# A change to a kernel

A Trainium2 kernel in raw Bass. Each change is traced through the code before it is run; then its result is given, and at the end why.

## The inputs

The reference program's inputs, by name, type and shape:

~~~text
x: float32 [8, 512, 512]
condB_theta: float32 [8]
condB_phi: float32 [8]
condB_t: float32 [8]
condB_safetyscore: float32 [8]
condB_gatescore: float32 [8]
L1_cond_W1: float32 [128, 512]
L1_cond_b1: float32 [512]
L1_cond_W2: float32 [512, 512]
L1_cond_b2: float32 [512]
L1_cond_Wsc: float32 [512, 512]
L1_cond_bsc: float32 [512]
L1_cond_Wsh: float32 [512, 512]
L1_cond_bsh: float32 [512]
L1_cond_gamma: float32 [512, 512]
L1_cond_beta: float32 [512, 512]
L1_cond_W_in: float32 [512, 512]
L1_cond_b_in: float32 [512]
L1_cond_W_out: float32 [512, 512]
L1_cond_b_out: float32 [512]
L2_cond_U: float32 [512, 32]
L2_cond_V: float32 [512, 32]
L2_cond_safety_bias: float32 [512]
L2_cond_gate_w1: float32 [128, 512]
L2_cond_gate_b1: float32 [128]
L2_cond_gate_w2: float32 [1, 128]
L2_cond_gate_b2: float32 [1]
L2_cond_resp_w: float32 [512, 32]
L2_cond_resp_b: float32 [512]
L3_cond_Wq: float32 [512, 512]
L3_cond_bq: float32 [512]
L3_cond_Wk: float32 [512, 512]
L3_cond_bk: float32 [512]
L3_cond_Wv: float32 [512, 512]
L3_cond_bv: float32 [512]
L3_cond_Wo: float32 [512, 512]
L3_cond_bo: float32 [512]
L3_cond_W1: float32 [512, 2048]
L3_cond_b1: float32 [2048]
L3_cond_W2: float32 [2048, 512]
L3_cond_b2: float32 [512]
L3_cond_gamma1: float32 [512]
L3_cond_beta1: float32 [512]
L3_cond_gamma2: float32 [512]
L3_cond_beta2: float32 [512]
~~~

## The kernel

This version passes the check below. Parts that the changes do not touch are left out, as marked.

~~~python
import itertools
from contextlib import ExitStack
import numpy as np
import concourse.bass as bass
import concourse.mybir as mybir
from concourse.alu_op_type import AluOpType as ALU
F32 = mybir.dt.float32
F32R = mybir.dt.float32r
ACT = mybir.ActivationFunctionType
P = 128
B, S, D = 8, 512, 512
J = D // P
T = S // P
H, DH = 16, 32
HG = P // DH
G = H // HG
R = 32
FF = 2048
M = FF // P
PAIRS = B // 2
LN_EPS = 1e-5
GS_EPS = 1e-8
MASKED = -1e30
INV_SQRT_DH = float(1.0 / np.sqrt(DH))
TWO_PI = 2.0 * np.pi
TWO_PI_1 = 6.28125
TWO_PI_2 = float(np.float32(np.round((TWO_PI - TWO_PI_1) * 2.0**21) / 2.0**21))
TWO_PI_3 = float(TWO_PI - TWO_PI_1 - TWO_PI_2)
ROUND = 12582912.0
SIN_MAX = 3.1415925
SMALLS = [
    ("t", B), ("theta", B), ("phi", B), ("safety", B), ("gate", B), ("freq", 1),
    ("quarter", 5 * B), ("half_pi", 5 * B), ("t_b1", J), ("t_b2", J), ("b_sc", J), ("b_sh", J),
    ("b_in", J), ("b_out", J), ("gate_b1", 1), ("gate_w2", 1), ("gate_b2", 1), ("safety_bias", J),
    ("resp_b", J), ("bq", G), ("bk", G), ("bv", G), ("bo", J), ("b1", M), ("b2", J),
    ("gamma1", J), ("beta1", J), ("gamma2", J), ("beta2", J),
]
SMALL_AT, _n = {}, 0
for _name, _width in SMALLS:
    SMALL_AT[_name] = (_n, _width)
    _n += _width
N_SMALLS = _n
CT, ST_, NST, CP, SP_, NSP, SCALE, SHIFT = 0, 1, 2, 3, 4, 5, 6, 6 + J
N_PA = 6 + 2 * J
STRENGTH, GATE, GATE_1, GB2 = 0, 1, 2, 3
N_PB = 3 + J
def small(smalls, name, col=None):
    at, width = SMALL_AT[name]
    return smalls[:, at:at + width] if col is None else smalls[:, at + col:at + col + 1]
def aligned(address):
    return -(-address // 32) * 32
def sample_at(ap, b):
    return ap[bass.ds(b, 1), :, :, :].rearrange("b p j t -> (b p) j t")
def three_pass(pe, out, hi_lo_pairs, start=True, stop=True):
    n = len(hi_lo_pairs)
    for k, (w_hi, w_lo, x_hi, x_lo) in enumerate(hi_lo_pairs):
        pe.matmul(out, w_hi, x_hi, start=start and k == 0, stop=False)
        pe.matmul(out, w_hi, x_lo, start=False, stop=False)
        last = pe.matmul(out, w_lo, x_hi, start=False, stop=stop and k == n - 1)
    return last
def wait_apart(eng, sem, value, waited):
    eng.wait_ge(sem, value)
    eng.sem_inc(waited, 1)
SEQ = [(0, 0)] + [block for b in range(B) for block in ([(0, b + 1)] if b + 1 < B else []) + [(1, b)]]
AT = {block: n for n, block in enumerate(SEQ)}
XSLOTS, ZSLOTS, HSLOTS, PSLOTS = 4, 3, 3, 6
QKV_HI, QKV_LO = (0, 2, 5), (1, 3, 4)
MEAN_OF = 1.0 / (S * D)
STATS = ([[(1, 0, 0), (1, 1, 3)], [(2, 0, 0), (2, 1, 3), (3, 0, 5), (3, 1, 7)]]
         + [[(n + 2, 0, (0, 4)[n % 2]), (n + 2, 1, (3, 7)[n % 2])] for n in range(2, 2 * B - 3)]
         + [[], [(2 * B - 1, 0, 0), (2 * B - 1, 1, 3)], []])
def modulation_phase(nc, io, keep, psum):
    smalls, ident, pa = keep["smalls"], keep["ident"], keep["pa"]
    with ExitStack() as ctx:
        def sb(name, shape, dt=F32):
            return ctx.enter_context(nc.sbuf_tensor("a_" + name, shape, dt))
        def sem(name):
            return nc.alloc_semaphore("a_" + name)
        flat = lambda a: a.rearrange("p j s -> p (j s)")
        x = [keep["samples"][:, 0, :, :], keep["samples"][:, 1, :, :], keep["tokens"][:], keep["result"][:]]
        z = [sb(f"z{n}", [P, J, S])[:] for n in range(ZSLOTS)]
        z2 = z[2]
        third = sb("hl", [P, 2 * J, S], F32R)
        hi, lo = ([a[:, J * part:J * (part + 1), :] for a in (keep["normed"], keep["stack"][0], third)] for part in range(2))
        angle, turns, sines = sb("angle", [P, 5 * B]), sb("turns", [P, 5 * B]), sb("sines", [P, 5 * B])
        wt1 = keep["raw"][:, 5, 2, :].rearrange("p (j k) -> p j k", j=J)
        junk = flat(keep["raw"][:, 5, 0:2, :]).bitcast(mybir.dt.bfloat16)
        wt2, wsc, wsh = (keep["raw"][:, n, :, :].rearrange("p j (a k) -> p j a k", a=J) for n in range(3))
        h1, h2, pick = sb("h1", [P, J, DH]), sb("h2", [P, J, DH]), sb("pick", [P, B])
        spread_out = [z2[:, n, :] for n in range(3)]
        raw_in, raw_out = keep["raw"][:, 3, :, :], keep["raw"][:, 4, :, :]
        w_hi = [keep["w_in_hi"], keep["w_out_hi"]]
        w_lo = [keep["w_in_lo"], keep["w_out_lo"]]
        whole = lambda w: w[:].rearrange("p j a k -> p (j a k)") if not isinstance(w, bass.AP) else w.rearrange("p j a k -> p (j a k)")
        to_nmean, to_var = (keep["raw"][:, 5, 3, n * P:(n + 1) * P] for n in range(2))
        sums, ssq = sb("sums", [P, 2 * B, J]), sb("ssq", [P, 2 * B])
        nmean, var, inv = sb("nmean", [P, 2 * B]), sb("var", [P, 2 * B]), sb("inv", [P, 2 * B])
        eps = sb("eps", [P, 1])
        gs_x, gs_gram, gs_inv = keep["gs_x"], keep["gs_gram"], keep["gs_inv"]
        gs_a, gs_t = keep["gs_state"][:, 0, :], keep["gs_state"][:, 1, :]
        gs_half, root, norm = sb("gs_half", [2 * R, 1]), sb("gs_root", [2 * R, 1]), sb("gs_norm", [2 * R, 1])
        row, square, excess, cut_a, cut_t = sb("gs_row", [2 * R, R]), *(sb("gs_" + n, [2 * R, 1]) for n in ("square", "excess", "cut_a", "cut_t"))
        small_ld, uv_ld = sem("small_ld"), sem("uv_ld")
        tw_ld = [sem(f"tw_ld{n}") for n in range(4)]
        win_ld, wout_ld, gamma_ld, beta_ld = sem("win_ld"), sem("wout_ld"), sem("gamma_ld"), sem("beta_ld")
        x_ld, stored = ([sem(f"{n}{s}") for s in range(XSLOTS)] for n in ("x_ld", "stored"))
        ident_made, consts_made = sem("ident_made"), sem("consts_made")
        angles, mlp_act = sem("angles"), sem("mlp_act")
        t_full, h2_set, pa_made = sem("t_full"), sem("h2_set"), sem("pa_made")
        out_act, out_dve = sem("out_act"), sem("out_dve")
        w_hi_set, w_lo_set = sem("w_hi_set"), sem("w_lo_set")
        cross, rotated = sem("cross"), sem("rotated")
        mean_full, nmean_set, squared, var_full, inv_set = (sem(n) for n in ("mean_full", "nmean_set", "squared", "var_full", "inv_set"))
        centred, shifted, silu, hi_set = sem("centred"), sem("shifted"), sem("silu"), sem("hi_set")
        lo_set, var_set = sem("lo_set"), sem("var_set")
        product, biased, result = sem("product"), sem("biased"), sem("result")
        gs_full, gs_set, gs_row, gs_root, gs_norms, gs_chain, gs_t_made = (
            sem("gs_" + n) for n in ("full", "set", "row", "root", "norms", "chain", "t_made"))
        bank = lambda u: psum[:, u % PSLOTS, :]
        stat_bank, gs_bank = psum[:, 6, :], psum[:, 7, :]
        t_bank = lambda k: psum[:, 2 + k, :]
        def freed(eng, u):
            st, b = SEQ[u // J]
            eng.wait_ge((biased, result)[st], J * b + u % J + 1)
        block = ctx.enter_context(nc.Block())
        @block.sync
        def _(sp):
            sp.dma_start(smalls[:], io["smalls"]).then_inc(small_ld, 16)
            sp.dma_start(gs_x[:], io["uv"]).then_inc(uv_ld, 16)
            sp.dma_start(wt1, io["t_w1"]).then_inc(tw_ld[0], 16)
            sp.dma_start(x[0], sample_at(io["x"], 0)).then_inc(x_ld[0], 16)
            sp.dma_start(wt2, io["t_w2"]).then_inc(tw_ld[1], 16)
            sp.dma_start(wsc, io["w_sc"]).then_inc(tw_ld[2], 16)
            sp.dma_start(wsh, io["w_sh"]).then_inc(tw_ld[3], 16)
            sp.dma_start(keep["gamma_t"][:], io["gamma_t"]).then_inc(gamma_ld, 16)
            sp.dma_start(keep["beta_t"][:], io["beta_t"]).then_inc(beta_ld, 16)
            sp.dma_start(raw_in, io["w_in"]).then_inc(win_ld, 16)
            sp.dma_start(x[1], sample_at(io["x"], 1)).then_inc(x_ld[1], 16)
            sp.dma_start(raw_out, io["w_out"]).then_inc(wout_ld, 16)
            for b in (2, 3):
                sp.dma_start(x[b], sample_at(io["x"], b)).then_inc(x_ld[b], 16)
            sp.wait_ge(t_full, 5)
            sp.wait_ge(w_lo_set, 2)
            for n, w in enumerate(("wq", "wk", "wv")):
                sp.dma_start(keep["raw"][:, QKV_LO[n], :, :], io[w]).then_inc(keep["w_ld"][n], 16)
            for b in range(B):
                s = b % XSLOTS
                sp.wait_ge(result, J * (b + 1))
                sp.dma_start(sample_at(io["x1"], b), x[s]).then_inc(stored[s], 16)
                if b + XSLOTS < B:
                    sp.wait_ge(stored[s], 16)
                    sp.dma_start(x[s], sample_at(io["x"], b + XSLOTS)).then_inc(x_ld[s], 16)
            for s in range(XSLOTS):
                sp.wait_ge(stored[s], 16 * (B // XSLOTS))
        @block.gpsimd
        def _(pool):
            pool.memset(to_nmean, -MEAN_OF).then_inc(consts_made, 1)
            pool.memset(to_var, MEAN_OF).then_inc(consts_made, 1)
            pool.memset(eps[:], LN_EPS / MEAN_OF / P).then_inc(consts_made, 1)
            pool.memset(h1[:], 0.0)
            pool.memset(h2[:], 0.0).then_inc(consts_made, 1)
            pool.memset(gs_half[:], 0.5).then_inc(gs_t_made, 1)
            def gs_length(i):
                pool.wait_ge(gs_row, i + 1)
                pool.tensor_tensor(root[:], row[:, i:i + 1], gs_half[:], ALU.pow).then_inc(gs_root, 1)
                pool.wait_ge(gs_root, i + 1)
                pool.tensor_scalar(norm[:], root[:], GS_EPS, None, ALU.add).then_inc(gs_norms, 1)
            def deviation(n):
                pool.wait_ge(var_set, n + 1)
                pool.tensor_tensor(inv[:, n:n + 1], var[:, n:n + 1], keep["minus_half"][:, 0:1], ALU.pow).then_inc(inv_set, 1)
            pool.memset(ident[:], 0.0).then_inc(ident_made, 1)
            pool.memset(keep["minus_half"][:], -0.5).then_inc(consts_made, 1)
            pool.wait_ge(consts_made, 5)
            pool.wait_ge(ident_made, 1)
            pool.affine_select(out=ident[:], in_=ident[:], compare_op=ALU.not_equal, fill=1.0, base=0,
                               pattern=[[-1, P]], channel_multiplier=1).then_inc(ident_made, 1)
            pool.wait_ge(ident_made, 2)
            pool.tensor_tensor(pick[:], ident[:, 0:B], ident[:, DH:DH + B], ALU.add).then_inc(ident_made, 1)
            for j in (2, 3):
                pool.wait_ge(ident_made, j + 1)
                pool.tensor_tensor(pick[:], pick[:], ident[:, j * DH:j * DH + B], ALU.add).then_inc(ident_made, 1)
            pool.wait_ge(ident_made, 5)
            pool.tensor_tensor(gs_t, ident[0:2 * R, 0:R], ident[0:2 * R, R:2 * R], ALU.add).then_inc(gs_t_made, 1)
            pool.wait_ge(gs_t_made, 2)
            left = iter(range(R))
            def gs_lengths(count=1):
                for i in itertools.islice(left, count):
                    gs_length(i)
            deviation(0)
            deviation(1)
            gs_lengths()
            for k in range(B + 1):
                first, second = AT.get((1, k)), AT.get((0, k + 2))
                if first is not None:
                    gs_lengths()
                    deviation(first)
                gs_lengths(3 if k else 1)
                if second is not None:
                    deviation(second)
                gs_lengths(1 if k else 0)
        @block.vector
        def _(dve):
            done, left = [0], iter(range(R))
            def chain(ins):
                done[0] += 1
                ins.then_inc(angles, 1)
                dve.wait_ge(angles, done[0])
            def gs_first():
                dve.wait_ge(gs_full, 1)
                dve.tensor_copy(gs_gram[:], gs_bank[0:2 * R, 0:R])
                dve.tensor_copy(gs_a, gs_bank[0:2 * R, 0:R]).then_inc(gs_set, 1)
                dve.wait_ge(gs_t_made, 2)
                gs_row_of(0)
            def gs_row_of(i):
                dve.wait_ge(gs_set, 2 * i + 1)
                dve.transpose(row[:], gs_a[:, i:i + 1].to_broadcast([2 * R, R])).then_inc(gs_row, 1)
            def gs_step():
                for i in itertools.islice(left, 1):
                    seen = 5 * i
                    dve.wait_ge(gs_norms, i + 1)
                    dve.reciprocal(gs_inv[:, i:i + 1], norm[:]).then_inc(gs_chain, 1)
                    if i + 1 < R:
                        dve.wait_ge(gs_chain, seen + 1)
                        dve.tensor_tensor(square[:], gs_inv[:, i:i + 1], gs_inv[:, i:i + 1], ALU.mult).then_inc(gs_chain, 1)
                        dve.wait_ge(gs_chain, seen + 2)
                        dve.tensor_scalar(excess[:], row[:, i:i + 1], square[:], 2.0, ALU.mult, ALU.subtract).then_inc(gs_chain, 1)
                        dve.tensor_scalar(cut_t[:], gs_t[:, i:i + 1], square[:], -1.0, ALU.mult, ALU.mult).then_inc(gs_chain, 1)
                        dve.wait_ge(gs_chain, seen + 3)
                        dve.tensor_scalar(cut_a[:], gs_a[:, i:i + 1], excess[:], square[:], ALU.mult, ALU.mult).then_inc(gs_chain, 1)
                        dve.wait_ge(gs_chain, seen + 5)
                        behind = slice(i + 1, R)
                        for part, cut in ((gs_a, cut_a), (gs_t, cut_t)):
                            dve.scalar_tensor_tensor(part[:, behind], row[:, behind], cut[:], part[:, behind], ALU.mult, ALU.add).then_inc(gs_set, 1)
                        gs_row_of(i + 1)
            def rotate(b, half):
                n, s = AT[0, b], b % XSLOTS
                c = (CT, CP)[half]
                dve.wait_ge(x_ld[s], 16 * (b // XSLOTS + 1))
                dve.wait_ge(cross, J * b + 2 * half + 2)
                xs = flat(x[s][:, 2 * half:2 * half + 2, :])
                dve.scalar_tensor_tensor(xs, xs, pa[:, b, c:c + 1], flat(z[n % ZSLOTS][:, 2 * half:2 * half + 2, :]),
                                         ALU.mult, ALU.add, accum_out=sums[:, n, half:half + 1]).then_inc(rotated, 1)
            def mean(n):
                width = (2, J)[SEQ[n][0]]
                dve.wait_ge(mean_full, n + 1)
                dve.tensor_reduce(nmean[:, n:n + 1], stat_bank[:, 0:width], mybir.AxisListType.X, ALU.add).then_inc(nmean_set, 1)
            def centre(n):
                st, b = SEQ[n]
                src = z[n % ZSLOTS] if st else x[b % XSLOTS]
                dve.wait_ge(nmean_set, n + 1)
                if st:
                    dve.wait_ge(squared, n + 1)
                else:
                    dve.wait_ge(rotated, 2 * b + 2)
                for half in range(2):
                    at = slice(2 * half, 2 * half + 2)
                    dve.scalar_tensor_tensor(flat(z[n % ZSLOTS][:, at, :]), flat(src[:, at, :]), nmean[:, n:n + 1],
                                             flat(keep["gamma_t"][:, at, :]), ALU.add, ALU.mult).then_inc(centred, 1)
            def spread(n):
                dve.wait_ge(var_full, n + 1)
                dve.tensor_copy(var[:, n:n + 1], stat_bank[:, J:J + 1]).then_inc(var_set, 1)
            def shift(n, *halves):
                dve.wait_ge(inv_set, n + 1)
                for half in halves or (0, 1):
                    zs = flat(z[n % ZSLOTS][:, 2 * half:2 * half + 2, :])
                    dve.wait_ge(centred, 2 * n + half + 1)
                    dve.scalar_tensor_tensor(zs, zs, inv[:, n:n + 1], flat(keep["beta_t"][:, 2 * half:2 * half + 2, :]),
                                             ALU.mult, ALU.add).then_inc(shifted, 1)
            def low(n, *halves):
                for half in halves or (0, 1):
                    at = slice(2 * half, 2 * half + 2)
                    dve.wait_ge(hi_set, J * n + 2 * half + 2)
                    dve.tensor_tensor(flat(lo[n % HSLOTS][:, at, :]), flat(z[n % ZSLOTS][:, at, :]),
                                      flat(hi[n % HSLOTS][:, at, :]).bitcast(F32), ALU.subtract).then_inc(lo_set, 1)
            def finish(b, jo):
                dve.wait_ge(product, J * AT[1, b] + jo + 1)
                xs = x[b % XSLOTS][:, jo, :]
                dve.scalar_tensor_tensor(xs, bank(J * AT[1, b] + jo), small(smalls, "b_out", jo), xs, ALU.add, ALU.add,
                                         accum_out=keep["pooled"][:, b, jo:jo + 1]).then_inc(result, 1)
            def weight_split(k, raw):
                dve.tensor_copy(whole(w_hi[k]), raw).then_inc(w_hi_set, 1)
                weight_low(k, whole(w_lo[k]), raw, whole(w_hi[k]))
            def weight_low(k, out, raw, high):
                dve.wait_ge(w_hi_set, k + 1)
                dve.tensor_tensor(out, raw, high.bitcast(F32), ALU.subtract).then_inc(w_lo_set, 1)
            dve.wait_ge(small_ld, 16)
            dve.tensor_scalar(angle[:, 0:B], small(smalls, "t"), 5000.0, small(smalls, "freq"), ALU.mult, ALU.mult)
            dve.tensor_copy(angle[:, B:2 * B], small(smalls, "theta"))
            dve.tensor_copy(angle[:, 2 * B:3 * B], small(smalls, "theta"))
            dve.tensor_copy(angle[:, 3 * B:4 * B], small(smalls, "phi"))
            chain(dve.tensor_copy(angle[:, 4 * B:5 * B], small(smalls, "phi")))
            chain(dve.scalar_tensor_tensor(turns[:], angle[:], 1.0 / TWO_PI, small(smalls, "quarter"), ALU.mult, ALU.add))
            chain(dve.tensor_scalar(turns[:], turns[:], ROUND, None, ALU.add))
            chain(dve.tensor_scalar(turns[:], turns[:], -ROUND, None, ALU.add))
            for step in (TWO_PI_1, TWO_PI_2, TWO_PI_3):
                chain(dve.scalar_tensor_tensor(angle[:], turns[:], -step, angle[:], ALU.mult, ALU.add))
            chain(dve.tensor_tensor(angle[:], angle[:], small(smalls, "half_pi"), ALU.add))
            chain(dve.tensor_scalar(angle[:], angle[:], SIN_MAX, -SIN_MAX, ALU.min, ALU.max))
            dve.wait_ge(mlp_act, 1)
            sine = lambda k: sines[:, k * B:(k + 1) * B]
            dve.tensor_copy(pa[:, :, ST_], sine(1))
            dve.tensor_scalar(pa[:, :, NST], sine(1), -1.0, None, ALU.mult)
            dve.tensor_copy(pa[:, :, CT], sine(2))
            dve.tensor_copy(pa[:, :, SP_], sine(3))
            dve.tensor_scalar(pa[:, :, NSP], sine(3), -1.0, None, ALU.mult)
            dve.tensor_copy(pa[:, :, CP], sine(4)).then_inc(angles, 1)
            dve.wait_ge(angles, 10)
            rotate(0, 0)
            dve.wait_ge(t_full, 3)
            dve.wait_ge(consts_made, 4)
            dve.tensor_tensor(h2[:, :, 0:B], t_bank(0)[:, 0:J * B].rearrange("p (j b) -> p j b", j=J),
                              small(smalls, "t_b2").unsqueeze(2).to_broadcast([P, J, B]), ALU.add).then_inc(h2_set, 1)
            rotate(0, 1)
            mean(0)
            dve.wait_ge(t_full, 4)
            dve.tensor_copy(spread_out[2], t_bank(3)).then_inc(out_dve, 1)
            dve.wait_ge(gamma_ld, 16)
            centre(0)
            spread(0)
            dve.wait_ge(t_full, 5)
            for k, col, b_name in ((0, SCALE, "b_sc"), (1, SHIFT, "b_sh")):
                dve.tensor_tensor(pa[:, :, col:col + J].rearrange("p b j -> p j b"),
                                  t_bank(k)[:, 0:J * B].rearrange("p (j b) -> p j b", j=J),
                                  small(smalls, b_name).unsqueeze(2).to_broadcast([P, J, B]), ALU.add).then_inc(pa_made, 1)
            dve.wait_ge(beta_ld, 16)
            shift(0)
            dve.wait_ge(win_ld, 16)
            weight_split(0, flat(raw_in))
            low(0)
            rotate(1, 0)
            rotate(1, 1)
            mean(1)
            centre(1)
            spread(1)
            shift(1)
            dve.wait_ge(wout_ld, 16)
            weight_split(1, flat(raw_out))
            low(1)
            gs_first()
            for k in range(B + 1):
                first, second = AT.get((1, k)), AT.get((0, k + 2))
                prev = AT.get((0, k + 1)) if k else None
                if prev is not None:
                    shift(prev, 0)
                if first is not None:
                    mean(first)
                if prev is not None:
                    shift(prev, 1)
                if first is not None:
                    gs_step()
                    centre(first)
                    spread(first)
                if k:
                    finish(k - 1, 0)
                else:
                    rotate(2, 0)
                    rotate(2, 1)
                gs_step()
                if prev is not None:
                    low(prev, 0)
                if first is not None:
                    shift(first, 0)
                if prev is not None:
                    low(prev, 1)
                if first is not None:
                    shift(first, 1)
                if k:
                    finish(k - 1, 1)
                    gs_step()
                if k == B - 1:
                    low(first)
                if k:
                    finish(k - 1, 2)
                if k and second is not None:
                    rotate(k + 2, 0)
                    rotate(k + 2, 1)
                if k:
                    finish(k - 1, 3)
                    gs_step()
                if first is not None and second is not None or k == B - 2:
                    low(first, 0)
                if second is not None:
                    mean(second)
                    centre(second)
                if first is not None and second is not None or k == B - 2:
                    low(first, 1)
                if second is not None:
                    spread(second)
                if k:
                    gs_step()
        @block.scalar
        def _(act):
            def crosses(b, half):
                n, s = AT[0, b], b % XSLOTS
                act.wait_ge(x_ld[s], 16 * (b // XSLOTS + 1))
                if n >= ZSLOTS:
                    act.wait_ge(lo_set, 2 * (n - ZSLOTS + 1))
                for j, c in ((0, ST_), (1, NST)) if half == 0 else ((2, SP_), (3, NSP)):
                    act.activation(z[n % ZSLOTS][:, j, :], x[s][:, j ^ 1, :], ACT.Copy, scale=pa[:, b, c:c + 1]).then_inc(cross, 1)
            def squares(n):
                st, b = SEQ[n]
                act.wait_ge(nmean_set, n + 1)
                if st == 0:
                    act.wait_ge(rotated, 2 * b + 2)
                else:
                    act.wait_ge(biased, J * (b + 1))
                act.activation(junk, flat(z[n % ZSLOTS] if st else x[b % XSLOTS]), ACT.Square, bias=nmean[:, n:n + 1],
                               accum_out=ssq[:, n:n + 1]).then_inc(squared, 1)
            def silu_high(n, j):
                b, zs = SEQ[n][1], z[n % ZSLOTS][:, j, :]
                act.wait_ge(shifted, 2 * n + j // 2 + 1)
                act.activation(zs, zs, ACT.Silu, bias=pa[:, b, SHIFT + j:SHIFT + j + 1],
                               scale=pa[:, b, SCALE + j:SCALE + j + 1]).then_inc(silu, 1)
                act.wait_ge(silu, J * n + j + 1)
                if j == 0 and n >= HSLOTS:
                    act.wait_ge(product, J * (n - HSLOTS + 1))
                act.activation(hi[n % HSLOTS][:, j, :], zs, ACT.Copy).then_inc(hi_set, 1)
            def bias(b, jo):
                n = AT[1, b]
                act.wait_ge(product, J * AT[0, b] + jo + 1)
                if jo == 0 and n >= ZSLOTS:
                    act.wait_ge(lo_set, 2 * (n - ZSLOTS + 1))
                act.activation(z[n % ZSLOTS][:, jo, :], bank(J * AT[0, b] + jo), ACT.Identity, bias=small(smalls, "b_in", jo),
                               accum_out=sums[:, n, jo:jo + 1]).then_inc(biased, 1)
            act.wait_ge(angles, 9)
            act.activation(sines[:], angle[:], ACT.Sin).then_inc(mlp_act, 1)
            act.wait_ge(t_full, 1)
            act.wait_ge(consts_made, 4)
            for j in range(J):
                ins = act.activation(h1[:, j, 0:B], t_bank(0)[:, j * B:(j + 1) * B], ACT.Silu, bias=small(smalls, "t_b1", j))
            ins.then_inc(mlp_act, 1)
            act.wait_ge(angles, 10)
            crosses(0, 0)
            act.wait_ge(t_full, 2)
            act.activation(spread_out[0], t_bank(1), ACT.Copy).then_inc(out_act, 1)
            crosses(0, 1)
            act.wait_ge(t_full, 4)
            act.activation(spread_out[1], t_bank(2), ACT.Copy).then_inc(out_act, 1)
            squares(0)
            act.wait_ge(pa_made, 2)
            for j in range(J):
                silu_high(0, j)
            crosses(1, 0)
            crosses(1, 1)
            squares(1)
            bias(0, 0)
            bias(0, 1)
            silu_high(1, 0)
            silu_high(1, 1)
            bias(0, 2)
            silu_high(1, 2)
            silu_high(1, 3)
            bias(0, 3)
            for k in range(B + 1):
                first, second = AT.get((1, k)), AT.get((0, k + 2))
                prev = AT.get((0, k + 1)) if k else None
                evac = k + 1 < B
                if first is not None:
                    squares(first)
                if prev is not None:
                    for j in range(J):
                        silu_high(prev, j)
                if second is not None:
                    crosses(k + 2, 0)
                    crosses(k + 2, 1)
                if first is not None:
                    silu_high(first, 0)
                    silu_high(first, 1)
                if evac:
                    bias(k + 1, 0)
                if first is not None:
                    silu_high(first, 2)
                    silu_high(first, 3)
                if evac:
                    bias(k + 1, 1)
                if second is not None:
                    squares(second)
                if evac:
                    bias(k + 1, 2)
                    bias(k + 1, 3)
        @block.tensor
        def _(pe):
            def mean(n):
                st, b = SEQ[n]
                if n:
                    pe.wait_ge(inv_set, n)
                if st:
                    pe.wait_ge(biased, J * (b + 1))
                else:
                    pe.wait_ge(rotated, 2 * b + 2)
                width = (2, J)[st]
                pe.matmul(stat_bank[:, 0:width], to_nmean, sums[:, n, 0:width], start=True, stop=True).then_inc(mean_full, 1)
            def variance(n):
                pe.wait_ge(squared, n + 1)
                pe.matmul(stat_bank[:, J:J + 1], to_var, ssq[:, n:n + 1], start=True, stop=False)
                pe.matmul(stat_bank[:, J:J + 1], to_var, eps[:], start=False, stop=True).then_inc(var_full, 1)
            def gs_products():
                pe.wait_ge(uv_ld, 16)
                for h in range(2):
                    for j in range(J):
                        last = pe.matmul(gs_bank[h * R:(h + 1) * R, 0:R], gs_x[:, h, :, j], gs_x[:, h, :, j], start=j == 0,
                                         stop=j == J - 1, tile_position=(0, h * R))
                last.then_inc(gs_full, 1)
            def half_tile(n, jo, half):
                st, u = SEQ[n][0], J * n + jo
                if half == 0 and u >= PSLOTS:
                    freed(pe, u - PSLOTS)
                for j in (2 * half, 2 * half + 1):
                    if jo == 0 and j % 2 == 0:
                        pe.wait_ge(lo_set, 2 * n + half + 1)
                    last = three_pass(pe, bank(u), [(w_hi[st][:, j, jo, :], w_lo[st][:, j, jo, :], hi[n % HSLOTS][:, j, :],
                                                     lo[n % HSLOTS][:, j, :])], start=j == 0, stop=j == J - 1)
                if half:
                    last.then_inc(product, 1)
            gs_products()
            pe.wait_ge(consts_made, 3)
            pe.wait_ge(tw_ld[0], 16)
            pe.wait_ge(mlp_act, 1)
            for j in range(J):
                last = pe.matmul(t_bank(0)[:, j * B:(j + 1) * B], wt1[:, j, :], sines[:, 0:B], start=True, stop=True)
            last.then_inc(t_full, 1)
            def in_rows(k, w, h):
                for j in range(J):
                    last = pe.matmul(t_bank(k)[j * DH:(j + 1) * DH, :], h[:, j, :], w[:, j, :, :].rearrange("p a k -> p (a k)"),
                                     start=True, stop=True, tile_position=(0, j * DH))
                return last
            def in_columns(k, rows):
                for jo in range(J):
                    last = pe.matmul(t_bank(k)[:, jo * B:(jo + 1) * B], rows[:, jo * P:(jo + 1) * P], pick[:], start=True, stop=True)
                return last
            pe.wait_ge(tw_ld[1], 16)
            pe.wait_ge(mlp_act, 2)
            in_rows(1, wt2, h1).then_inc(t_full, 1)
            pe.wait_ge(out_act, 1)
            pe.wait_ge(ident_made, 5)
            in_columns(0, spread_out[0]).then_inc(t_full, 1)
            mean(0)
            pe.wait_ge(h2_set, 1)
            pe.wait_ge(tw_ld[2], 16)
            in_rows(2, wsc, h2)
            pe.wait_ge(tw_ld[3], 16)
            in_rows(3, wsh, h2).then_inc(t_full, 1)
            pe.wait_ge(out_act, 2)
            in_columns(0, spread_out[1])
            pe.wait_ge(out_dve, 1)
            in_columns(1, spread_out[2]).then_inc(t_full, 1)
            variance(0)
            pe.wait_ge(w_lo_set, 1)
            for n in range(2 * B):
                st, b = SEQ[n]
                if n == AT[1, 0]:
                    pe.wait_ge(w_lo_set, 2)
                for at in range(2 * J):
                    half_tile(n, at // 2, at % 2)
                    for block_n, kind, when in STATS[n]:
                        if at == when:
                            (mean, variance)[kind](block_n)
GROUPS = G * B
SLOTS = range(-G - 1, GROUPS + G)
STEPS = 12
AFTER = B
U_TILES = ((T - 1,), (T - 2, 0), (1,))
UNITS = HG * len(U_TILES)
ROWS_AT = [P * t * (t + 1) // 2 for t in range(T)]
WIDTH = P * T * (T + 1) // 2
KEYS_AT = {0: 0, 1: S, 3: 2 * S - P, 2: 2 * S}
CTX_ORDER = (0, 1, 3, 2)
TURNS = [((0,), (0,)), ((0,), (1, 3)), ((1,), (0,)), ((1,), (1, 3)), ((0, 1), (2,)),
         ((2,), (0,)), ((2,), (1, 3)), ((3,), (0,)), ((3,), (1, 3)), ((2, 3), (2,))]
TURN_AT = (5, 6, 8, 9, 10, 11, 12, 14, 15, 16)
TURN_IN = {at % STEPS: k for k, at in enumerate(TURN_AT)}
TURNS_BY_DVE = {0: (0, 3, 6, 11), 1: (0, 3, 6, 11), 2: (0, 3, 5, 6, 9, 11), 3: (0, 3, 6, 11)}
V_LATER = (1, 3, 2)
def present(*samples):
    return all(0 <= b < B for b in samples)
def turn_at(n, u):
    k = TURN_IN.get(u)
    m = None if k is None else n - TURN_AT[k] // STEPS
    return (m, k) if k is not None and 0 <= m < GROUPS else None
def values_in(n):
    b, g = divmod(n, G)
    if g == 3 and present(b + 1):
        return b + 1, (0,) + (V_LATER if b + 1 == 0 else ())
    return b, (V_LATER if g == 0 and b and present(b) else ())
# ... lines 585 to 612 left out
def exps_until(n, u):
    return T * HG * n + T * (u // len(U_TILES)) + sum(len(t) for t in U_TILES[:u % len(U_TILES) + 1])
def attention_phase(nc, io, keep, psum):
    smalls, ident, pb, pooled = keep["smalls"], keep["ident"], keep["pb"], keep["pooled"]
    with ExitStack() as ctx:
        def sb(name, shape, dt=F32):
            return ctx.enter_context(nc.sbuf_tensor("b_" + name, shape, dt))
        def sem(name):
            return ctx.enter_context(nc.semaphore("b_" + name))
# ... lines 622 to 683 left out
        def wait_full(eng, name):
            eng.wait_ge(pj_full, PJ[name] + 1)
        def wait_taken(eng, name):
            who, count = PJ_TAKEN[PJ[name]]
            eng.wait_ge({"act": pj_act, "dve": pj_dve}[who], count)
        def wait_context(eng, n, j):
            eng.wait_ge(v_done, T * n + CTX_ORDER.index(j) + 1)
        def wait_stack(eng, n, heads):
            for h in heads:
                eng.wait_ge(stack_ld[h], 16 * 3 * (n + 1))
        def turn_out(eng, m, k, taken):
            heads, tiles = TURNS[k]
            if m:
                wait_context(eng, m - 1, tiles[-1])
            eng.wait_ge(t_full, len(TURNS) * m + k + 1)
            at, width = KEYS_AT[tiles[0]], S // len(heads)
            out = turned[:, heads[0]:heads[-1] + 1, at:at + width]
            return out, tn(m, k).rearrange("p (h q) -> p h q", h=len(heads))
        def dve_turns(n, u):
            return u in TURNS_BY_DVE[n % G]
# ... lines 704 to 714 left out
            def stack_rows(n):
                if n >= 2:
                    sp.wait_ge(s_full, UNITS * (n - 1))
                wait_taken(sp, ("k", *divmod(n, G)))
                for h in range(HG):
                    for row, (a, step) in enumerate(((1, 1), (0, 2), (1, 2))):
                        sp.dma_start(stack[n % 2][row * DH:(row + 1) * DH, 2 * h:2 * h + 2, :].bitcast(F32),
                                     qk[h * DH:(h + 1) * DH, a:a + step + 1:step, :]).then_inc(stack_ld[h], 16)
            def steered_out(b):
                wait_taken(sp, ("st", b, J - 1))
                sp.dma_start(sample_at(io["x2"], b), x[:]).then_inc(x2_st, 16)
            def sample_in(b):
                wait_full(sp, ("tin", b - 1, T - 1))
                sp.wait_ge(x2_st, 16 * b)
                sp.dma_start(x[:], sample_at(io["x1"], b)).then_inc(x_ld, 16)
            def attention_out(b, j):
                wait_taken(sp, ("wo", b, j))
                sp.dma_start(sample_at(io["d"], b)[:, j, :], d_out[:, j % 2, :]).then_inc(d_st[j % 2], 16)
            def first_after():
                wait_stack(sp, GROUPS - 1, range(HG))
                sp.dma_start(qk, sample_at(io["x2"], 0)).then_inc(sample_ld, 16)
                for k in range(2):
                    sp.wait_ge(d_st[k], 16 * 2)
                sp.wait_ge(xl_set, J * B)
                sp.dma_start(tok, sample_at(io["d"], 0)).then_inc(sample_ld, 16)
            def w_ahead(n):
                if n == 0:
                    wait_full(sp, ("k", B - 1, G - 1))
                src = io["w1"][:, n, :] if n < J else io["w2"][:, (n - J) * (M // J):(n - J + 1) * (M // J), :].rearrange("p m d -> p (m d)")
                sp.dma_start(keep["raw"][:, n, :, :].rearrange("p j d -> p (j d)"), src).then_inc(keep["w_ld"][n], 16)
# ... lines 745 to 777 left out
            def prepare_rstd(b):
                pool.wait_ge(mv_set, T * (b + 1))
                pool.tensor_scalar(var[:], mv[:, :, 1], LN_EPS, None, ALU.add).then_inc(var_set, 1)
                pool.wait_ge(var_set, b + 1)
                pool.tensor_tensor(rstd[:], var[:], keep["minus_half"][:], ALU.pow).then_inc(rstd_set, 1)
            def spread_recs(n):
                pool.wait_ge(rec_set, n + 1)
                if n:
                    wait_full(pool, ("bc", *divmod(n - 1, G)))
                pool.tensor_copy(rec_rows, recs[:].rearrange("p h t -> p t h").unsqueeze(3).to_broadcast([P, T, HG, DH])).then_inc(rec_spread, 1)
            def split(b, j):
                wait_taken(pool, ("tb", b, j))
                if b and j == 0:
                    wait_full(pool, ("k", b - 1, G - 1))
                    wait_full(pool, ("v", b - 1, V_LATER[-1]))
                pool.tensor_copy(by_tile(xh[:, j, :]), scaled(b, j)).then_inc(xh_set, 1)
                pool.wait_ge(xh_set, J * b + j + 1)
                pool.tensor_tensor(by_tile(xl[:, j, :]), scaled(b, j), by_tile(xh[:, j, :].bitcast(F32)), ALU.subtract).then_inc(xl_set, 1)
# ... lines 796 to 853 left out
            def result_constants():
                for j in range(J):
                    dve.tensor_scalar(pb[:, :, GB2 + j], small(smalls, "gate"), small(smalls, "b2", j), None, ALU.mult)
                dve.tensor_copy(pb[:, :, GATE], small(smalls, "gate"))
                dve.tensor_scalar(pb[:, :, GATE_1], small(smalls, "gate"), -1.0, None, ALU.add)
# ... lines 859 to 873 left out
            def qk_low(b, g, m):
                name = ("qk"[m], b, g)
                dve.wait_ge(qk_hi, 2 * (G * b + g) + m + 1)
                dve.scalar_tensor_tensor(qk[:, 3 * m, :].bitcast(F32R), pj(name), bias[m][:, g:g + 1], qk[:, 1 + m, :],
                                         ALU.add, ALU.subtract).then_inc(pj_dve, 1)
            def p_low(b):
                dve.wait_ge(p_hi, b + 1)
                dve.tensor_tensor(psb[R:2 * R, :], pj(("p", b, 0))[R:2 * R, :], psb[R:2 * R, :].bitcast(F32),
                                  ALU.subtract).then_inc(pj_dve, 1)
            def steered(b, j):
                wait_full(dve, ("st", b, j))
                dve.scalar_tensor_tensor(x[:, j, :], pj(("st", b, j)), pb[:, b, STRENGTH:STRENGTH + 1], x[:, j, :], ALU.mult,
                                         ALU.add).then_inc(pj_dve, 1)
            def statistics(b, t):
                wait_taken(dve, ("tin", b, t))
                dve.bn_stats(st[:, t, :], tokens_of(b)[:, t, :]).then_inc(stat_set, 1)
                dve.wait_ge(stat_set, T * b + t + 1)
                dve.bn_aggr(mv[:, t, :], st[:, t, :]).then_inc(mv_set, 1)
            def normalise(b, t):
                if t == 0:
                    dve.wait_ge(rstd_set, b + 1)
                dve.tensor_scalar(tokens_of(b)[:, t, :], tokens_of(b)[:, t, :], mv[:, t, 0:1], rstd[:, t:t + 1], ALU.subtract,
                                  ALU.mult).then_inc(normed, 1)
            def invert(n):
                dve.wait_ge(e_act, exps_until(n, UNITS - 1))
                if n:
                    dve.wait_ge(rec_spread, n)
                dve.reciprocal(recs[:], sums[n % 2][:]).then_inc(rec_set, 1)
            def over_sums(n):
                name = ("bc", *divmod(n, G))
                wait_full(dve, name)
                dve.wait_ge(ctx_out, n + 1)
                dve.tensor_tensor(ctx_at(n), ctx_at(n), pj(name), ALU.mult).then_inc(pj_dve, 1)
            def ctx_low(n):
                dve.wait_ge(ch_set, n + 1)
                dve.scalar_tensor_tensor(low_at(n), ctx_at(n), bias[2][:, n % G:n % G + 1], ch[:, n % G, :].bitcast(F32), ALU.add,
                                         ALU.subtract).then_inc(cl_set, 1)
            def turn_copy(m, k):
                out, got = turn_out(dve, m, k, t_dve)
                dve.tensor_copy(out, got).then_inc(t_dve, 1)
            def wo_low(j):
                dve.wait_ge(w_hi_set, j + 1)
                dve.tensor_tensor(w_lo["wo"][:, j, :], wo_raw[:, j, :], w_hi["wo"][:, j, :].bitcast(F32), ALU.subtract).then_inc(w_lo_set, 1)
            def w1_low(n):
                dve.wait_ge(w_hi_set, J + n + 1)
                dve.tensor_tensor(w1_lo[n], w1_raw[n], w1_hi[n].bitcast(F32), ALU.subtract).then_inc(w_lo_set, 1)
# ... lines 920 to 970 left out
            def weight_high(n):
                act.wait_ge(keep["w_ld"][n], 16)
                act.activation(qkv_hi[n], qkv_raw[n], ACT.Copy).then_inc(qkv_hi_set, 1)
# ... lines 974 to 993 left out
            def turn_copy(m, k):
                out, got = turn_out(act, m, k, t_act)
                act.activation(out, got, ACT.Copy).then_inc(t_act, 1)
            def qk_high(b, g, m):
                name, n = ("qk"[m], b, g), G * b + g
                if n and m == 0:
                    wait_stack(act, n - 1, range(HG))
                wait_full(act, name)
                act.activation(qk[:, 1 + m, :].bitcast(F32R), pj(name), ACT.Identity, bias=bias[m][:, g:g + 1]).then_inc(qk_hi, 1)
            def values_out(b, t):
                wait_full(act, ("v", b, t))
                if b and t:
                    wait_context(act, G * b - 1, t)
                if b > 1 and t == 0:
                    wait_context(act, G * (b - 1) - 1, t)
                act.activation(v_at(b, t), pj(("v", b, t)), ACT.Copy).then_inc(pj_act, 1)
# ... lines 1010 to 1018 left out
            def scale_back(b, j):
                gamma, beta = ("gamma1", "beta1") if b < AFTER else ("gamma2", "beta2")
                wait_full(act, ("tb", b, j))
                act.activation(scaled(b, j), by_tile(pj(("tb", b, j))), ACT.Identity, bias=small(smalls, beta, j),
                               scale=small(smalls, gamma, j)).then_inc(pj_act, 1)
            def p_high(b):
                wait_full(act, ("p", b, 0))
                act.activation(psb[0:3 * R, :], pj(("p", b, 0))[0:3 * R, :], ACT.Copy).then_inc(p_hi, 1)
            def context_out(n):
                wait_context(act, n, CTX_ORDER[-1])
                if n >= G + 1:
                    wait_full(act, ("wo", (n - G - 1) // G, J - 1))
                act.activation(ctx_at(n), ctx_bank, ACT.Copy).then_inc(ctx_out, 1)
            def ctx_high(n):
                wait_taken(act, ("bc", *divmod(n, G)))
                if n >= G:
                    wait_full(act, ("wo", n // G - 1, J - 1))
                act.activation(ch[:, n % G, :], ctx_at(n), ACT.Identity, bias=bias[2][:, n % G:n % G + 1]).then_inc(ch_set, 1)
            def attention_result(b, j):
                wait_full(act, ("wo", b, j))
                if 2 * b + j // 2:
                    act.wait_ge(d_st[j % 2], 16 * (2 * b + j // 2))
                act.activation(d_out[:, j % 2, :], pj(("wo", b, j)), ACT.Identity, bias=small(smalls, "bo", j)).then_inc(pj_act, 1)
            def wo_high(j):
                if j == 0:
                    act.wait_ge(wo_ld, 16)
                act.activation(w_hi["wo"][:, j, :], wo_raw[:, j, :], ACT.Copy).then_inc(w_hi_set, 1)
            def w1_high(n):
                act.wait_ge(keep["w_ld"][n], 32 if n < 3 else 16)
                act.wait_ge(s_full, UNITS * (GROUPS - 1 + n // 2))
                act.activation(w1_hi[n], w1_raw[n], ACT.Copy).then_inc(w_hi_set, 1)
# ... lines 1050 to 1108 left out
            def claim(name):
                k = PJ[name]
                if k >= 2:
                    who, count = PJ_TAKEN[k - 2]
                    pe.wait_ge({"act": pj_act, "dve": pj_dve}[who], count)
                return pj(name)
            def p_piece(b, j):
                name = ("p", b, 0)
                if j == 0:
                    pe.wait_ge(x_ld, 16 * (b + 1))
                    claim(name)
                last = pe.matmul(pj(name)[0:3 * R, :], uo[:, j, :, :].rearrange("p k r -> p (k r)"), x[:, j, :], start=j == 0, stop=j == J - 1)
                if j == J - 1:
                    last.then_inc(pj_full, 1)
            def steer_piece(b, j):
                if j == 0:
                    wait_taken(pe, ("p", b, 0))
                out = claim(("st", b, j))
                pe.matmul(out, steer[:, j, :], psb[:], start=True, stop=True).then_inc(pj_full, 1)
# ... lines 1128 to 1137 left out
            def tokens_back(b, j):
                if j == 0:
                    pe.wait_ge(normed, T * (b + 1))
                out = claim(("tb", b, j))
                for t in range(T):
                    last = pe.transpose(out[:, t * P:(t + 1) * P], tokens_of(b)[:, t, j * P:(j + 1) * P], ident[:])
                last.then_inc(pj_full, 1)
# ... lines 1145 to 1218 left out
            def recs_back(n):
                pe.wait_ge(rec_spread, n + 1)
                out = claim(("bc", *divmod(n, G)))
                for t in range(T):
                    last = pe.transpose(out[:, t * P:(t + 1) * P], rec_rows[:, t, :, :].rearrange("p h d -> p (h d)"), ident[:])
                last.then_inc(pj_full, 1)
# ... lines 1225 to 1310 left out
def feed_forward_phase(nc, io, keep, psum):
    smalls, ident, pb = keep["smalls"], keep["ident"], keep["pb"]
    MID_AT, TIN_AT, BACK_AT = 4, 5, 10
    with ExitStack() as ctx:
        def sb(name, shape, dt=F32):
            return ctx.enter_context(nc.sbuf_tensor("c_" + name, shape, dt))
        def sem(name):
            return ctx.enter_context(nc.semaphore("c_" + name))
# ... lines 1319 to 1358 left out
        def w2_tile(w, m, jo):
            at = m % (M // J) * D + jo * P
            return w[J + m // (M // J)][:, at:at + P]
# ... lines 1362 to 1370 left out
            def load(b):
                sp.dma_start(x, sample_at(io["x2"], b)).then_inc(x_ld, 16)
                sp.dma_start(d, sample_at(io["d"], b)).then_inc(d_ld, 16)
            def sample(b, ahead):
                if ahead:
                    wait_apart(sp, base_set, J * (b + 1), waited["sp"])
                    load(b + 1)
                wait_apart(sp, out_set, J * (b + 1), waited["sp"])
                sp.dma_start(sample_at(io["out"], b), base[:]).then_inc(out_st, 16)
# ... lines 1380 to 1387 left out
            def norm(b):
                wait_apart(pool, mv_set, T * (b + 1), waited["pool"])
                pool.tensor_scalar(var[:], mv[:, :, 1], LN_EPS, None, ALU.add).then_inc(var_set, 1)
                wait_apart(pool, var_set, b + 1, waited["pool"])
                pool.tensor_tensor(rstd[:], var[:], keep["minus_half"][:], ALU.pow).then_inc(rstd_set, 1)
            def sample(i, s, ahead):
                b = 2 * i + s
                if ahead:
                    norm(b + 1)
                for j in range(J):
                    wait_apart(pool, gated, J * b + J + j + 1, waited["pool"])
                    pool.tensor_scalar(base[:, j, :], base[:, j, :], cur[s][:, GB2 + j:GB2 + j + 1], None,
                                       ALU.add).then_inc(out_set, 1)
# ... lines 1401 to 1411 left out
            def weight_low(n):
                dve.wait_ge(w_hi_set, n - J + 1)
                dve.tensor_tensor(w_lo[n], w_raw[n], w_hi[n].bitcast(F32), ALU.subtract).then_inc(w_lo_set, 1)
# ... lines 1415 to 1417 left out
            def add_attention(b, j):
                if j == 0:
                    wait_apart(dve, x_ld, 16 * (b + 1), waited["dve"])
                    wait_apart(dve, d_ld, 16 * (b + 1), waited["dve"])
                dve.tensor_tensor(x[:, j, :], x[:, j, :], d[:, j, :], ALU.add).then_inc(mid_set, 1)
            def start_result(s, b, j):
                if j == 0:
                    wait_apart(dve, out_st, 16 * (b + 1), waited["dve"])
                    wait_apart(dve, cur_set, b + 1, waited["dve"])
                    wait_apart(dve, mid_set, J * (b + 1), waited["dve"])
                dve.scalar_tensor_tensor(base[:, j, :], d[:, j, :], cur[s][:, GATE_1:GATE_1 + 1], x[:, j, :], ALU.mult,
                                         ALU.add).then_inc(base_set, 1)
            def statistics(b, t):
                dve.wait_ge(tok_set, T * b + t + 1)
                dve.bn_stats(st[:, t, :], tok[:, t, :]).then_inc(stat_set, 1)
                wait_apart(dve, stat_set, T * b + t + 1, waited["dve"])
                dve.bn_aggr(mv[:, t, :], st[:, t, :]).then_inc(mv_set, 1)
            def normalise(b):
                dve.wait_ge(rstd_set, b + 1)
                for t in range(T):
                    dve.tensor_scalar(tok[:, t, :], tok[:, t, :], mv[:, t, 0:1], rstd[:, t:t + 1], ALU.subtract,
                                      ALU.mult).then_inc(normed, 1)
            def norm_low(s, b, j):
                dve.wait_ge(h_hi_set, J * b + j + 1)
                dve.tensor_tensor(by_tile(h_lo[s][:, j, :]), scaled(j), by_tile(h_hi[s][:, j, :].bitcast(F32)),
                                  ALU.subtract).then_inc(h_lo_set, 1)
            def split(b, m):
                n, k = M * b + m, m % 2
                wait_apart(dve, gelu_set, n + 3, waited["dve"])
                wait_apart(dve, added, n + 1, waited["dve"])
                dve.tensor_copy(act_hi[k][:], act_f[:]).then_inc(act_hi_set, 1)
                dve.wait_ge(act_hi_set, n + 3)
                dve.tensor_tensor(act_lo[k][:], act_f[:], act_hi[k][:].bitcast(F32), ALU.subtract).then_inc(act_lo_set, 1)
# ... lines 1451 to 1490 left out
            def weight_high(n):
                act.wait_ge(*raw_ld[n - J])
                act.activation(w_hi[n], w_raw[n], ACT.Copy).then_inc(w_hi_set, 1)
            act.sem_inc(gelu_set, 2)
            def tokens(b, t):
                act.wait_ge(tin_full, T * b + t + 1)
                act.activation(tok[:, t, :], turn(t), ACT.Copy).then_inc(tok_set, 1)
            def norm_high(s, b, j):
                act.wait_ge(tback_full, J * b + j + 1)
                act.activation(scaled(j), by_tile(turn(j)), ACT.Identity, bias=small(smalls, "beta2", j),
                               scale=small(smalls, "gamma2", j)).then_inc(h_set, 1)
                act.wait_ge(h_set, J * b + j + 1)
                act.activation(by_tile(h_hi[s][:, j, :]), scaled(j), ACT.Copy).then_inc(h_hi_set, 1)
            def gelu(b, m):
                n = M * b + m
                wait_apart(act, act_lo_set, n + 2, waited["act"])
                act.wait_ge(hidden_full, n + 1)
                act.activation(act_f[:], hidden(m), ACT.Gelu, bias=small(smalls, "b1", m)).then_inc(gelu_set, 1)
# ... lines 1509 to 1535 left out
            def tokens(b, t):
                if t == 0:
                    wait_apart(pe, mid_set, J * (b + 1), waited["pe"])
                if t >= 2:
                    wait_apart(pe, tok_set, T * b + t - 1, waited["pe"])
                for j in range(J):
                    last = pe.transpose(turn(t)[:, j * P:(j + 1) * P], x[:, j, t * P:(t + 1) * P], ident[:])
                last.then_inc(tin_full, 1)
            def back(b, j):
                if j == 0:
                    wait_apart(pe, normed, T * (b + 1), waited["pe"])
                if j >= 2:
                    wait_apart(pe, h_set, J * b + j - 1, waited["pe"])
                for t in range(T):
                    last = pe.transpose(turn(j)[:, t * P:(t + 1) * P], tok[:, t, j * P:(j + 1) * P], ident[:])
                last.then_inc(tback_full, 1)
            def first_product(s, b, m):
                n, at = M * b + m, slice(m * P, (m + 1) * P)
                if m == 0:
                    wait_apart(pe, h_lo_set, J * (b + 1), waited["pe"])
                wait_apart(pe, gelu_set, n + 1, waited["pe"])
                three_pass(pe, hidden(m), [(w_hi[j][:, at], w_lo[j][:, at], h_hi[s][:, j, :], h_lo[s][:, j, :])
                                           for j in range(J)]).then_inc(hidden_full, 1)
# ... lines 1559 to 1592 left out
    def rows_of(a):
        return a.reshape(P, J, *a.shape[1:])
    def cols_of(a):
        return np.moveaxis(a.reshape(*a.shape[:-1], P, J), -1, -2)
    def every(a):
        return np.broadcast_to(a.reshape(1, -1), (P, a.size))
# ... lines 1599 to 1632 left out
def build(nc, io):
    with ExitStack() as ctx:
        def sb(name, shape, dt=F32):
            return ctx.enter_context(nc.sbuf_tensor("k_" + name, shape, dt))
        psum = ctx.enter_context(nc.psum_tensor("psum", [P, 8, 512], F32))
# ... lines 1638 to 1640 left out
        keep = {
# ... lines 1642 to 1646 left out
            "d_st": [ctx.enter_context(nc.semaphore(f"d_st{n}")) for n in range(2)],
            "sample_ld": ctx.enter_context(nc.semaphore("sample_ld")),
            "w_ld": [ctx.enter_context(nc.semaphore(f"w_ld{n}")) for n in range(6)],
        }
        with ExitStack() as middle:
            for n, shape in (("pa", [P, B, N_PA]), ("pooled", [P, B, J]),
                             ("gs_x", [P, 2, R, J]), ("gs_state", [2 * R, 2, R]), ("gs_gram", [2 * R, R]), ("gs_inv", [2 * R, R])):
                keep[n] = middle.enter_context(nc.sbuf_tensor("k_" + n, shape, F32))
            with ExitStack() as first:
                for k, part in enumerate(("hi", "lo")):
                    keep[f"w_in_{part}"] = keep["stack"][1][:, J * k:J * (k + 1), :].rearrange("p j (a k) -> p j a k", a=J)
                    keep[f"w_out_{part}"] = first.enter_context(nc.sbuf_tensor(f"k_w_out_{part}", [P, J, J, P], F32R))
                for n in ("gamma_t", "beta_t"):
                    keep[n] = first.enter_context(nc.sbuf_tensor("k_" + n, [P, J, S], F32))
# ... lines 1661 to 1663 left out
def kernel(**inputs):
# ... lines 1665 to 1668 left out
    io = {n: nc.dram_tensor("in_" + n, a.shape, mybir.dt.from_np(a.dtype), kind="ExternalInput").ap()
          for n, a in arrays.items()}
    shape = (B, P, J, S)
    for n in ("x1", "x2", "d"):
        io[n] = nc.dram_tensor(n, shape, F32, kind="Internal").ap()
    io["out"] = nc.dram_tensor("out", shape, F32, kind="ExternalOutput").ap()
# ... lines 1675 to 1678 left out
~~~

## The check

Each version is built for the chip and then run in the instruction-level simulator with its race detector on. The run must end, and the outputs must be finite and agree with the reference within bounds. A version can fail by a data race, a semaphore race, a deadlock, NaN or inf, wrong values, a read of memory that it has not written, or a refusal by the build. The simulator fills memory that was never written with NaN and refuses most reads of bytes that still belong to an earlier tile.

## Change 1, to the kernel above

~~~diff
--- before.py
+++ after.py
@@ -358,6 +358,7 @@
                 gs_step()
                 if prev is not None:
                     low(prev, 0)
+                    gs_step()
                 if first is not None:
                     shift(first, 0)
                 if prev is not None:
~~~

### Trace

1. The diff has one hunk, in the vector block of `modulation_phase`, in `for k in range(B + 1)`. Under `if prev is not None:`, after `low(prev, 0)`, a `gs_step()` is added. It touches `norm`, `gs_inv`, `square`, `excess`, `cut_t`, `cut_a`, `gs_a`, `gs_t`, `row`, and semaphores `gs_norms` (waited), `gs_chain`, `gs_set` and `gs_row`. It touches no PSUM bank.

2. Operand legality and data order. `gs_step` is an existing helper driven by `left = iter(range(R))`, so an extra call only consumes the next `i` earlier. Do the counts inside still hold? `seen = 5 * i` depends on `i`: five `gs_chain` increments per step (reciprocal, square, excess, cut_t, cut_a), with waits at seen+1, +2, +3 and +5. The numbering travels with `i`, so it stays right. `row` is rewritten by `gs_row_of(i + 1)` only after `gs_norms >= i + 1`, so Pool's read of `row[:, i:i+1]` has finished. Pool rewrites `norm` only after `gs_row >= i + 2`, which follows the reciprocal. These close.

3. Total of steps. Before the change, k=0 gives 2 calls and k=1..6 give 5 each, total 32 = R. After it, `prev = AT.get((0, k + 1))` exists for k=1..6, so those give 6 each: 2 + 5·6 = 32 at the end of k=5. Later calls find `left` empty and emit nothing. All 32 steps are still issued.

4. Pool's order is unchanged: `deviation(0)`, `deviation(1)`, `gs_lengths()` = length 0. Then:
   - k=0: length 1, deviation(AT[1,0]=2), length 2, deviation(AT[0,2]=3).
   - k=1: length 3, deviation(4), lengths 4, 5, 6, deviation(AT[0,3]=5), length 7.
   - k=2: length 8, deviation(AT[1,2]=6), lengths 9, 10, 11, deviation(AT[0,4]=7), length 12.

5. Does Vector's new order ask for a length that Pool has put behind a deviation Vector has not fed? Step i opens with `dve.wait_ge(gs_norms, i + 1)`; its increment comes from `gs_length(i)`. Deviation n opens with `pool.wait_ge(var_set, n + 1)`, whose only increment is in `spread(n)` on Vector.
   - k=0 on Vector: step 0, spread(2), step 1, spread(3). Lengths 0 and 1 precede deviation(2). Fine.
   - k=1: step 2, spread(4), step 3, step 4 (the new call), step 5 after `finish(0, 1)`, step 6 after `finish(0, 3)`, spread(5), step 7. Step 2 needs length 2, which precedes deviation(3), already fed. Step 6 needs length 6, which Pool issues before deviation(5). Step 7 needs length 7, after deviation(5), already fed by spread(5). This trip still runs.

6. k=2 on Vector: step 8 (under `first is not None`), spread(6), step 9, step 10 (new), step 11 after `finish(1, 1)`, step 12 after `finish(1, 3)`, then `mean(second)`, `centre(second)`, `spread(7)`, then step 13.
   Step 12 waits `gs_norms >= 13`. The thirteenth increment is by `gs_length(12)`, which Pool holds behind `deviation(7)`, which waits `var_set >= 8`. Spreads 0 to 6 have brought `var_set` to 7. The eighth increment is `spread(7)`, behind step 12 in Vector's program. Vector waits on Pool and Pool waits on Vector.

7. Could the count at k=2 be off by one, so that step 12 is really step 11? Before k=2 Vector has issued 2 + 6 = 8 steps, 0..7. Within k=2 before `spread(second)` the calls are: under `first`, the unconditional one, the new one, and the two under `if k`. That is five, 8..12. In the passing code k=2 begins with step 7 and reaches only step 10 before spread(7); length 10 sits ahead of deviation(7). The extra steps use up that slack: one at k=1 and a second at k=2. The cycle stands.

8. Remaining places. Scalar and Tensor code are unchanged, and neither increments `gs_norms` or `var_set` in the printed lines. `mean(7)`, `squares(7)` and `variance(7)` cannot release Pool, since `var_set` needs Vector itself. No new unordered access appears before this point: the Gram-Schmidt buffers are guarded by the same waits as in step 2, and `low(prev, 1)` and `shift(first, 0)` keep their own waits. The left-out lines belong to other phases or setup and do not enter this cycle.

9. Weighing. The one fault found is certain on every schedule: at k=2 Vector stops in step 12 at `gs_norms >= 13` while Pool stops in deviation(7) at `var_set >= 8`. No data or value fault is met sooner. The forecast is a deadlock.

Verdict before the run: it deadlocks (chance of passing: 2 in 100).

### Result

The version deadlocked.

~~~text
DeadlockException: Deadlock detected!
simulate(): machine quiescent with 35 timeline(s) still parked — deadlock:
  core 0 I-1396: parked on SemWait { wait: SyncWait { sync_type: semaphore, id: 141, ant_name: Some("a_nmean_set"), wait_mode: sem_ge_imm, wait_value: Some(8), wait_reg: None }, receive_overhead_ns: 4 }
  core 0 I-187: parked on SemWait { wait: SyncWait { sync_type: semaphore, id: 150, ant_name: Some("a_var_set"), wait_mode: sem_ge_imm, wait_value: Some(8), wait_reg: None }, receive_overhead_ns: 35 }
  core 0 I-2055: parked on SemWait { wait: SyncWait { sync_type: semaphore, id: 142, ant_name: Some("a_squared"), wait_mode: sem_ge_imm, wait_value: Some(8), wait_reg: None }, receive_overhead_ns: 29 }
[cut]
~~~

## Trying a fix

Steps 6 and 7 found it. `a_var_set` at 8 is `deviation(7)`; `a_nmean_set` at 8 fits `squares(7)`, and `a_squared` at 8 `variance(7)`, both starved by Vector. The `gs_norms` wait is not in the cut message. Pool must issue four lengths between deviations, matching Vector.

~~~diff
--- before.py
+++ after.py
@@ -195,5 +195,5 @@
                     gs_lengths()
                     deviation(first)
-                gs_lengths(3 if k else 1)
+                gs_lengths(4 if k else 1)
                 if second is not None:
                     deviation(second)
~~~

From k=1, Vector runs one step before `spread(first)`, four before `spread(second)` and one after; Pool now matches with 1, 4 and 1, one length ahead. Length 7 needs step 6, which precedes `spread(5)`; length 12 comes before `deviation(7)`. Length 31 needs step 30, which precedes the second spread at k=5. Both iterators end at 32. Buffers keep their waits, so the remaining risk is a fault hidden behind the deadlock. Chance of passing: 95 in 100.

The patched version passed the check.

The pass confirms that Pool's count of four ends the deadlock with the added `gs_step()` kept and all 32 steps issued; the patched version was not run on a chip. It cures the fault and gives up no part of the change. "Pool must issue four lengths between deviations" is too strong: by the printed counts, two lengths before `deviation(first)` and three after it from k=1, with k=0 left as it is, would also serve step 12 (not run).

## Why change 1 failed

The rule comes from the code: a wait cannot be met if its increment is queued on the other engine behind a wait that only this engine's later instructions can meet. Before the change, Vector's 1, 3 and 1 steps per trip from k=1 matched Pool's lengths, which kept one ahead. A chip would hang too (not run). The Trainium skill's "Debugging Trainium Hangs" lists unsatisfiable semaphore waits as a cause, and its TensorE page calls the VectorE queue strict FIFO.

The trace in hindsight. The forecast of the trace was right. Steps 6 and 7 decided it, and their counts hold: 8 steps before k=2, five more before `spread(7)`. The patched version bears this out, since one more length ahead of `deviation(second)` in each trip from k=1 was enough. One slip: step 2 says "five `gs_chain` increments per step", but for i = 31 the guard `if i + 1 < R` leaves one; the cycle is untouched. The finding did not rest on left-out lines.

To carry over. When a call is added to one side of a hand-matched producer and consumer schedule, keeping the total is not enough: compare, trip by trip, how many steps each engine issues before each shared wait, here steps before `spread(n)` against lengths before `deviation(n)`.
